# A change to a kernel

A Trainium2 kernel in raw Bass. Each change is traced through the code before it is run; then its result is given, and at the end why.

## The inputs

The reference program's inputs, by name, type and shape:

~~~text
x: float32 [8, 100, 256]
ctx_1024: float32 [8, 361, 256]
L0_xattn_Wq: float32 [256, 256]
L0_xattn_bq: float32 [256]
L0_xattn_Wk: float32 [256, 256]
L0_xattn_bk: float32 [256]
L0_xattn_Wv: float32 [256, 256]
L0_xattn_bv: float32 [256]
L0_xattn_Wp: float32 [256, 256]
L0_xattn_bp: float32 [256]
L0_ffn_ln_gamma: float32 [256]
L0_ffn_ln_beta: float32 [256]
L0_ffn_router_w: float32 [8, 256]
L0_ffn_gate_up_w: float32 [8, 1536, 256]
L0_ffn_down_w: float32 [8, 256, 768]
L0_ffn_shared_gate_up_w: float32 [512, 256]
L0_ffn_shared_down_w: float32 [256, 256]
L1_xattn_W: float32 [256, 256]
L1_xattn_b: float32 [256]
L1_ffn_router_w: float32 [8, 256]
L1_ffn_w1: float32 [8, 256, 1024]
L1_ffn_b1: float32 [8, 1024]
L1_ffn_w2: float32 [8, 1024, 256]
L1_ffn_b2: float32 [8, 256]
~~~

## The kernel

This version passes the check below. Parts that the changes do not touch are left out, as marked.

~~~python
import math
from collections import namedtuple
from contextlib import ExitStack
import numpy as np
import concourse.bass as bass
from concourse import mybir
NB, TOK, C = 8, 100, 256
KEYS = 361
HEADS = 16
HD = C // HEADS
KC = 2
P = 128
NE = 8
KCH = 3
KR = -(-KEYS // KCH)
KLAST = KEYS - (KCH - 1) * KR
FF0 = 768
FFS = 256
GU = 2 * FF0
FC0 = FF0 // P
PARTS = 3
GUP = GU // PARTS
EW = KC * GU + FC0 * C
TOPK = 2
ROWS0 = P // 2
EDGES0 = NB * TOK // ROWS0
TILES = (TOPK * NB * TOK + NE * (ROWS0 - 1)) // ROWS0
STEPS = TILES // 2
# ... lines 29 to 39 stand in the diff
PAY = 2 * C
PIECES = NB
PW = 2 * TOK
PIECE_BANKS = (0, 1, 2, 6)
WARM = 16
EPS = 1e-5
Z_FIRST = NB - 2
MOMENTS = 3
BANK = 512
CAP = math.ceil(1.5 * NB * TOK / NE)
HALF = CAP // 2
CONST = [("ident", P), ("minus_half", 1), ("headmask", KC * KV), ("earlier", P), ("ones", P), ("expert_m", NB * NE),
         ("tile_edge", NE * (TILES // 2)), ("tile_no", TILES), ("halves_first", TILES), ("count", HALF), ("edges0", EDGES0),
         ("edges1", 2), ("token", NB)]
CONST_EARLY = P + 1 + KC * KV
CONST_AT = {}
_at = 0
for _n, _w in CONST:
    CONST_AT[_n] = (_at, _w)
    _at += _w
CONST_W = _at
def constants():
    c = {n: np.zeros((P, w), np.float32) for n, w in CONST}
# ... lines 63 to 70 stand in the diff
    c["expert_m"][:] = np.tile(np.arange(NE) - NE, NB)
    c["tile_edge"][:] = np.tile(ROWS0 * np.arange(TILES // 2), NE)
    c["tile_no"][:] = np.arange(TILES)
    c["halves_first"][:] = np.concatenate([np.arange(0, TILES, 2), np.arange(1, TILES, 2)])
    c["count"][:] = np.arange(HALF)
    c["edges0"][:] = ROWS0 * np.arange(1, EDGES0 + 1)
    c["edges1"][:] = HALF * np.arange(1, 3)
    c["minus_half"][:] = -0.5
    c["token"][:] = TOK * np.arange(NB)[None, :] + t[:, None] - NT
    return np.concatenate([c[n] for n, _ in CONST], axis=1)
def after(eng, sem, n):
    if isinstance(n, int) and n <= 0:
        return
    eng.wait_ge(sem, n)
Beat = namedtuple("Beat", "n half pair")
def beat(j, k):
    return Beat(2 * j + k, k % 2, j + k // 2)
SEMS = """
x0_in x2_in x_in consts_in consts2_in wq_in wk_in wv_in bias_in rows_in ctx_0 ctx_1 ctx_2 small_in experts_in
rows_stored
moments0 rstd0 shift0 xn_ready xn_transposed xnT_ready
kq_done kq_biased kq_max kq_centered kq_exp v_done kq_sum q_recip k_recip q_ready vr_ready
kv_done kvm_ready q_transposed qT_ready attn_done den_recip attn_scaled q_plus_bv o_ready o_transposed oT_ready
proj_done x_plus_bp x1_ready
moments1 rstd1 n2_ready scaled_by_gamma nrm_ready nrm_transposed nrmT_ready
zero_pad
logits_done centred exponentials routing_step gap gap_exp hots_ready rank_done rank_copied
# ... lines 98 to 109 left out
def two_layers(nc, x_d, ctx_d, proj_w_d, bias_d, rows_d, routers_d, shared_w_d, experts_d, wx_d, bx_d,
               w1_d, b1_d, w2_d, b2_d, consts_d, out_d):
    f32, u32, i32 = mybir.dt.float32, mybir.dt.uint32, mybir.dt.int32
    ACT, ALU, AX = mybir.ActivationFunctionType, mybir.AluOpType, mybir.AxisListType
    ds = bass.ds
    ctx = ExitStack()
    with ctx:
        def sb(name, cols, dt=f32, rows=P):
            return ctx.enter_context(nc.sbuf_tensor(name, [rows, cols], dt))
        s = Sems(*[ctx.enter_context(nc.semaphore(n)) for n in SEMS])
        xg_dram = nc.dram_tensor("rows_of_layer0", (NT, C), f32, kind="Internal").ap()
        yg_dram = nc.dram_tensor("results_by_slot0", (SLOTS, C), f32, kind="Internal").ap()
        xe_dram = nc.dram_tensor("rows_of_layer1", (NT, PAY), f32, kind="Internal").ap()
        out_rows = out_d.rearrange("n t c -> (n t) c")
        wres = sb("wres", NE * EW)
        YG = 3
        LATE = 2
        class Region:
            def __init__(self, lo, hi, over=wres):
                self.at, self.hi, self.over = lo, hi, over
            def take(self, cols, rows=P):
                ap = self.over[0:rows, self.at:self.at + cols]
                self.at += cols
                assert self.at <= self.hi
                return ap
        ra = Region((NE - LATE) * EW, NE * EW)
        proj_w = ra.take(4 * KC * C)
        bias4 = ra.take(4 * C)
        rows4 = ra.take(4 * C)
# ... lines 139 to 145 stand in the diff
        xn3 = rc.take(C, TOK)
        xn3T = [rc.take(KC * TOK) for _ in range(2)]
        pT = rc.take(KCH * TOK, KR)
        pcT = rc.take(KC * TOK)
        yg = [rc.take(TOPK * C, TOK) for _ in range(YG)]
        p_sb = [rc.take(KCH * KR, TOK) for _ in range(2)]
        pay = rc.take(NB * PAY, TOK)
        w1 = [rc.take(KC * FF1) for _ in range(WB)]
        w2 = [rc.take(FC1 * C) for _ in range(WB)]
        early = Region(0, 4 * 2 * PAY)
        xe = [early.take(2 * PAY, HALF) for _ in range(4)] + [rc.take(2 * PAY, HALF) for _ in range(NE - 4)]
        xeT = rc.take(KC * CAP)
        hidT = rc.take(FC1 * CAP)
        yT = rc.take(KC * CAP)
        y1 = [rc.take(2 * C, HALF) for _ in range(2)]
        later_ctx = [rc.take(KC * KEYS) for _ in range(4)]
        consts = sb("consts", CONST_W)
        def const(name, rows=P):
            at, w = CONST_AT[name]
            return consts[0:rows, at:at + w]
        x_sb = sb("x_sb", NB * C, rows=TOK)
        routers = sb("routers", 2 * KC * NE)
        b1 = sb("b1", NE * FC1)
        b2 = sb("b2", NE * KC)
        bx = sb("bx", KC)
        others = ExitStack()
        def other(name, cols, rows=P):
# ... lines 173 to 181 left out
        free_a = sb("rest_of_others", NB * C + 2 * KC * NT + KC * 2 * FFS + KC * C - CH * GUP)
        xg = [sb(f"xg{h}", C) for h in range(2)]
        xgT = sb("xgT", KC * P)
        h_sb = sb("h_sb", FF0)
        hT = sb("hT", FF0)
        y_sb = [sb(f"y_sb{h}", C) for h in range(2)]
        free_b = sb("rest_of_work", work.shape[1] - 4 * C - KC * P - 2 * FF0)
        rf = Region(0, free_a.shape[1], free_a)
        wx = rf.take(KC * C)
        wxx = rf.take(KC * C)
        cT = [rf.take(KC * KEYS)] + later_ctx + later_ctx[0:3]
        b_row = rf.take(C, TOK)
        rg = Region(0, free_b.shape[1], free_b)
        w_nat = rg.take(KC * C)
        wide_b = rg.take(KC * TOK)
        bw = rg.take(KC)
        sh_sg = [work[:, work.shape[1] - (k + 1) * PW:work.shape[1] - k * PW] for k in range(4)]
        rt = Region(2 * C, 4 * C + KC * P + 2 * FF0, work)
        places = rt.take(TOPK * NB * ROWS0, TOK)
        tile_hot = rt.take(TOPK * NB * TILES, TOK)
        beyond = rt.take(TOPK * NB * EDGES0, TOK)
        pick12 = rt.take(TOPK * NB * NE, TOK)
        places1 = places[:, 0:NB * HALF]
        slot_hot = tile_hot[:, 0:NB * 4 * NE]
        rs = Region(0, work.shape[1], work)
        xnT = rs.take(KC * KR)
        q_sb = rs.take(C, TOK)
        q_bv = rs.take(C, TOK)
        qT = rs.take(KC * TOK)
        kvm = rs.take(KC * KV)
        o1 = rs.take(C, TOK)
        o_sb = rs.take(C, TOK)
        oT = rs.take(KC * TOK)
        xbp = rs.take(C, TOK)
        n2 = rs.take(C, TOK)
# ... lines 217 to 223 stand in the diff
        rstd0 = sb("rstd0", NB, rows=TOK)
        shift0 = sb("shift0", NB, rows=TOK)
        bn = {i: sb(f"bn{i}", 6, rows=TOK) for i in (1, 3, 4)}
        mv = {i: sb(f"mv{i}", 2, rows=TOK) for i in (1, 3, 4)}
        ve = {i: sb(f"ve{i}", 1, rows=TOK) for i in (1, 3, 4)}
        rstd = {i: sb(f"rstd{i}", 1, rows=TOK) for i in (1, 3, 4)}
        p_max = sb("p_max", 1, rows=TOK)
        p_neg = sb("p_neg", 1, rows=TOK)
        p_sum = [sb(f"p_sum{i}", 1, rows=TOK) for i in range(2)]
        p_rec = [sb(f"p_rec{i}", 1, rows=TOK) for i in range(2)]
        be = {n: sb("rt_" + n, NB * NE, rows=TOK) for n in "cent exp probs eq eqm masked half slothot".split()}
        hot12 = sb("hot12", TOPK * NB * NE, rows=TOK)
        be["hot1"], be["hot2"] = hot12[:, 0:NB * NE], hot12[:, NB * NE:]
        tb = {n: sb("rt_" + n, NB, rows=TOK) for n in "max sum rec idx top1 top2 gap egap gden g1 g2 pos halfno".split()}
        pairs = {n: sb("rt_" + n, TOPK * NB, rows=TOK) for n in "rank tile place tilen".split()}
        PAD = NB // 2
        sums = [sb(f"choices{w}", (PAD + NB + 2) * NE, rows=TOK) for w in (1, 2, 4, 8)]
        def blocks(w, first, n):
            return sums[w][:, first * NE:(first + n) * NE]
        hots = blocks(0, PAD + 1, NB + 1)
        over_edge = sb("over_edge", NE * (TILES // 2))
        tiles_n = sb("tiles_n", NE)
        tiles_scan = sb("tiles_scan", NE)
        first_tile = sb("first_tile", NE)
        index0 = sb("index0", STEPS, u32)
        zero8 = sb("zero8", NE)
# ... lines 250 to 255 left out
        psum = ctx.enter_context(nc.psum_tensor("psum", [P, 8 * BANK], f32))
        def bank(n, cols=BANK, rows=P, at=0):
            return psum[0:rows, n * BANK + at:n * BANK + at + cols]
        ident = const("ident")
        def split(ap, n):
            return ap.rearrange("p (n m) -> p n m", n=n)
        def each(ap, m):
            return ap.unsqueeze(2).to_broadcast([ap.shape[0], ap.shape[1], m])
# ... lines 264 to 267 left out
        def row(t, n, w=C):
# ... lines 269 to 299 left out
        def _(sp):
            def load_weights(n, sem):
                at = slice(n * KC * C, (n + 1) * KC * C)
# ... lines 303 to 368 left out
        def _(pool):
            def tt(out, a, b, op):
                return nc.gpsimd.tensor_tensor(out, a, b, op)
            def inverse_deviation(kind, n, steps, rstd_sem):
                after(pool, steps, MOMENTS * (n + 1))
                tt(rstd[kind][:, :], ve[kind][:, :], const("minus_half", TOK), ALU.pow).then_inc(rstd_sem, 1)
            def first_deviations(lo, hi):
                after(pool, s.moments0, 2 * hi + 1 + lo // 2)
                tt(rstd0[:, lo:hi], ve0[:, lo:hi], const("minus_half", TOK).to_broadcast([TOK, hi - lo]), ALU.pow).then_inc(s.rstd0, 1)
            def beat_a(t):
                a, b, c, d = stages(t, 4)
                if b is not None:
                    after(pool, s.q_recip, b + 1)
                    after(pool, s.q_transposed, b)
                    tt(split(q_sb, HEADS), split(kqe[0:TOK, 3 * C:4 * C], HEADS), each(q_r[:, :], HD), ALU.mult).then_inc(s.q_ready, 1)
                if c is not None:
                    after(pool, s.x1_ready, c)
                    tt(xbp, row(x_sb, c), rows4[0:TOK, C:2 * C], ALU.add).then_inc(s.x_plus_bp, 1)
                if b is not None:
                    after(pool, s.o_ready, b)
                    pool.wait_ge(s.q_ready, b + 1)
                    tt(q_bv, q_sb, rows4[0:TOK, 0:C], ALU.add).then_inc(s.q_plus_bv, 1)
                if d is not None:
                    after(pool, s.n2_ready, d + 1)
                    tt(n2, n2, rows4[0:TOK, 2 * C:3 * C], ALU.mult).then_inc(s.scaled_by_gamma, 1)
                    after(pool, s.xn_transposed, d + 1)
                    pool.wait_ge(s.scaled_by_gamma, d + 1)
                    tt(row(rows_sb, d), n2, rows4[0:TOK, 3 * C:4 * C], ALU.add).then_inc(s.nrm_ready, 1)
                if a is not None:
                    after(pool, s.kq_max, a + 1)
                    tt(split(kq, 4 * HEADS), split(kq, 4 * HEADS), each(kq_m[:, :], HD), ALU.subtract).then_inc(s.kq_centered, 1)
                if a == 0:
                    first_deviations(2, 4)
                if a == 2:
                    first_deviations(4, NB)
                if c is not None:
                    inverse_deviation(1, c, s.moments1, s.rstd1)
            after(pool, s.consts_in, 16)
            first_deviations(0, 2)
            for t in range(NB + 3):
                if t == 1:
                    after(pool, s.rows_in, 64)
                beat_a(t)
            after(pool, s.nrmT_ready, NB)
            for h in range(2):
                nc.gpsimd.memset(xg[h][:, :], 0.0).then_inc(s.zero_pad, 1)
            pool.wait_ge(s.zero_pad, 10)
            pool.wait_ge(s.rows_stored, 16 * NB)
            pool.wait_ge(s.index_ready, 1)
            for n in range(STEPS):
                after(pool, s.xg_transposed, n - 1)
                nc.gpsimd.indirect_dma_start(
                    out=xg[n % 2][:, :], out_offset=None, in_=xg_dram,
                    in_offset=bass.IndirectOffsetOnAxis(ap=index0[:, n:n + 1], axis=0),
                    bounds_check=NT - 1, oob_is_err=False).then_inc((s.xg_even, s.xg_odd)[n % 2], 16)
            after(pool, s.y_even, 16 * (STEPS // 2 + 1))
            after(pool, s.y_odd, 16 * (STEPS // 2 + 1))
            after(pool, s.down_done, STEPS)
            def gather(n):
                after(pool, s.x2_ready, n - YG + 1)
                for k in range(TOPK):
                    nc.gpsimd.indirect_dma_start(
                        out=yg[n % YG][:, k * C:(k + 1) * C], out_offset=None, in_=yg_dram,
                        in_offset=bass.IndirectOffsetOnAxis(ap=slots0[:, k * NB + n:k * NB + n + 1], axis=0)
                    ).then_inc((s.yg_0, s.yg_1, s.yg_2)[n % YG], 16)
            gather(0)
            gather(1)
            for t in range(-1, NB + 2):
                a, b, o = stages(t, 3)
                nxt = t + 1
                if nxt < NB:
                    inverse_deviation(3, nxt, s.moments3, s.rstd3)
                if o is not None:
                    inverse_deviation(4, o, s.moments4, s.rstd4)
                if nxt < NB:
                    after(pool, s.xn3_ready, nxt + 1)
# ... lines 445 to 468 left out
        def _(act):
# ... lines 470 to 494 left out
            def load_table(func):
                nc.scalar.activation(tb["egap"][0:1, 0:1], const("minus_half", 1), func)
            def beat_a(t):
                a, b, c, d = stages(t, 4)
                if b is not None:
# ... lines 500 to 504 left out
                    copy(qT, bank(5, KC * TOK)).then_inc(s.qT_ready, 1)
# ... lines 506 to 515 left out
                if a is not None:
# ... lines 517 to 519 left out
                    nc.scalar.activation(kqe, kq, ACT.Exp).then_inc(s.kq_exp, 1)
# ... lines 521 to 565 left out
            def context_rows(n):
                after(act, s.cn_done, n + 1)
                after(act, s.pc_done, n - 2)
                full = (KCH - 1) * C
                copy(c_nat[n % 3][:, 0:full], bank(2, full, KR))
# ... lines 571 to 578 left out
            def beat_c(t):
# ... lines 580 to 592 left out
                if b is not None:
                    after(act, s.p_transposed, b + 1)
                    after(act, s.pc_done, b)
                    full = (KCH - 1) * TOK
                    copy(pT[:, 0:full], bank(1, full, KR))
# ... lines 598 to 628 left out
        def _(dve):
            def tt(out, a, b, op):
                return nc.vector.tensor_tensor(out, a, b, op)
            def reduce(out, in_, op):
                return nc.vector.tensor_reduce(out, in_, AX.X, op)
            def moments(kind, n, src, steps, scale=None):
# ... lines 635 to 639 left out
                    nc.vector.tensor_scalar(ve[kind][:, :], mv[kind][:, 1:2], EPS, None, ALU.add).then_inc(steps, 1)
                else:
                    nc.vector.tensor_scalar(ve[kind][:, :], mv[kind][:, 1:2], *scale, ALU.mult, ALU.add).then_inc(steps, 1)
            def normalise(kind, n, out, src, rstd_sem):
                dve.wait_ge(rstd_sem, n + 1)
                return nc.vector.tensor_scalar(out, src, mv[kind][:, 0:1], rstd[kind][:, :], ALU.subtract, ALU.mult)
            def first_moments(lo, hi):
                done = 2 * lo + lo // 2 if lo < 4 else 10
                for n in range(lo, hi):
                    nc.vector.bn_stats(bn0[:, 6 * n:6 * (n + 1)], row(x_sb, n)).then_inc(s.moments0, 1)
                dve.wait_ge(s.moments0, done + hi - lo)
                for n in range(lo, hi):
                    nc.vector.bn_aggr(mv0[:, 2 * n:2 * (n + 1)], bn0[:, 6 * n:6 * (n + 1)]).then_inc(s.moments0, 1)
                dve.wait_ge(s.moments0, done + 2 * (hi - lo))
                nc.vector.tensor_scalar(ve0[:, lo:hi], split(mv0[:, :], NB)[:, lo:hi, 1], EPS, None, ALU.add).then_inc(s.moments0, 1)
            def first_norms(lo, hi):
                dve.wait_ge(s.rstd0, 1 + lo // 2)
                if lo > 0:
                    nc.vector.scalar_tensor_tensor(shift0[:, lo:hi], split(mv0[:, :], NB)[:, lo:hi, 0], -1.0, rstd0[:, lo:hi],
                                                   ALU.mult, ALU.mult).then_inc(s.shift0, 1)
                    return
                for n in range(lo, hi):
                    nc.vector.tensor_scalar(row(rows_sb, n), row(x_sb, n), mv0[:, 2 * n:2 * n + 1], rstd0[:, n:n + 1],
                                            ALU.subtract, ALU.mult).then_inc(s.xn_ready, 1)
            for t in ctxT:
                nc.vector.memset(split(t, KC)[:, :, KEYS:KCH * KR], 0.0).then_inc(s.zero_pad, 1)
            nc.vector.memset(split(xnT, KC)[:, :, TOK:KR], 0.0).then_inc(s.zero_pad, 1)
            for t in sums[:3]:
                nc.vector.memset(t[:, :], 0.0).then_inc(s.zero_pad, 1)
            nc.vector.memset(zero8[:, :], 0.0).then_inc(s.zero_pad, 1)
            after(dve, s.x0_in, 16)
            first_moments(0, 2)
            first_norms(0, 2)
            after(dve, s.bias_in, 16)
            after(dve, s.consts_in, 16)
            def shared_hidden(i):
                p, g = i // KC, i % KC
                after(dve, s.sh_silu, i + 1)
                tt(sh_hT[:, g * NT + p * PW:g * NT + (p + 1) * PW], sh_sg[i % 4], bank(PIECE_BANKS[i % 4], PW, at=C), ALU.mult).then_inc(s.sh_hid, 1)
            def shared_sum(n):
                after(dve, s.sh_down_done, n + 1)
                tt(row(x_sb, n), bank(SHARED_BANKS[n % 4], C, TOK), row(x_sb, n), ALU.add).then_inc(s.x1s_ready, 1)
            def beat_a(t):
                a, b, c, d = stages(t, 4)
                if a == 1:
                    first_norms(2, 4)
                if a == 3:
                    first_norms(4, NB)
                if b is not None:
                    after(dve, s.kq_exp, b + 1)
                    reduce(kq_s[:, :], split(kqe, 4 * HEADS), ALU.add).then_inc(s.kq_sum, 1)
                    dve.wait_ge(s.kq_sum, b + 1)
# ... lines 692 to 711 stand in the diff
                if d is not None:
                    after(dve, s.nrm_ready, d)
                    normalise(1, d, n2, row(x_sb, d), s.rstd1).then_inc(s.n2_ready, 1)
                if a is not None:
                    after(dve, s.kq_done, a + 1)
                    tt(kq, bank(0, 4 * C, KR), bias4[0:KR, :], ALU.add).then_inc(s.kq_biased, 1)
                    dve.wait_ge(s.kq_biased, a + 1)
                    reduce(kq_m[:, :], split(kq, 4 * HEADS), ALU.max).then_inc(s.kq_max, 1)
                if a == 0:
                    after(dve, s.x2_in, 16)
                    first_moments(2, 4)
                if a == 2:
                    after(dve, s.x_in, 16)
                    first_moments(4, NB)
                if b is not None:
                    after(dve, s.kv_done, b + 1)
                    tt(kvm, bank(6, KC * KV), const("headmask"), ALU.mult).then_inc(s.kvm_ready, 1)
                if c is not None:
                    after(dve, s.proj_done, c + 1)
                    after(dve, s.x_plus_bp, c + 1)
                    tt(row(x_sb, c), bank(3, C, TOK, at=C), xbp, ALU.add).then_inc(s.x1_ready, 1)
                    dve.wait_ge(s.x1_ready, c + 1)
                    moments(1, c, row(x_sb, c), s.moments1, (1.0 + EPS, EPS * EPS))
                if t == NB + 1:
                    for i in range(2):
                        shared_hidden(i)
            for t in range(NB + 3):
                beat_a(t)
            after(dve, s.consts2_in, 16)
            steps = [0]
            def then(ins):
                steps[0] += 1
                ins.then_inc(s.routing_step, 1)
                dve.wait_ge(s.routing_step, steps[0])
            def by_token(n):
                return split(be[n][:, :], NB)
            def probabilities(layer, at):
                after(dve, s.logits_done, NB * (layer + 1))
                logits = split(bank(at[0], NB * NE, TOK, at=at[1]), NB)
                then(reduce(tb["max"][:, :], logits, ALU.max))
                tt(by_token("cent"), logits, each(tb["max"][:, :], NE), ALU.subtract).then_inc(s.centred, 1)
                after(dve, s.exponentials, layer + 1)
                then(reduce(tb["sum"][:, :], by_token("exp"), ALU.add))
                then(nc.vector.reciprocal(tb["rec"][:, :], tb["sum"][:, :]))
                then(tt(by_token("probs"), by_token("exp"), each(tb["rec"][:, :], NE), ALU.mult))
            expert_m = split(const("expert_m", TOK), NB)
            def first_largest(src, top, hot):
                then(reduce(tb[top][:, :], by_token(src), ALU.max))
                then(tt(by_token("eq"), by_token(src), each(tb[top][:, :], NE), ALU.is_equal))
                then(tt(by_token("eqm"), by_token("eq"), expert_m, ALU.mult))
# ... lines 762 to 769 left out
            probabilities(0, LOGITS0)
            first_largest("probs", "top1", "hot1")
            then(nc.vector.scalar_tensor_tensor(be["masked"][:, :], be["hot1"][:, :], -4.0, be["probs"][:, :], ALU.mult, ALU.add))
# ... lines 773 to 782 left out
            then(tt(split(pick12, TOPK), bank(4, NB * NE, TOK).unsqueeze(1).to_broadcast([TOK, TOPK, NB * NE]), split(hot12[:, :], TOPK), ALU.mult))
            then(tt(split(over_edge[:, :], NE), each(bank(4, NE, P, at=NB * NE), TILES // 2), split(const("tile_edge"), NE), ALU.is_gt))
            then(reduce(rank, by_choice(pick12), ALU.add))
            then(reduce(tiles_n[:, :], split(over_edge[:, :], NE), ALU.add))
            then(tt(by_choice(beyond), each(rank, EDGES0), const("edges0", TOK).unsqueeze(1).to_broadcast([TOK, TOPK * NB, EDGES0]), ALU.is_ge))
# ... lines 788 to 790 left out
            then(nc.vector.scalar_tensor_tensor(place, tile, -float(ROWS0), rank, ALU.mult, ALU.add))
            then(tt(by_choice(pick12), by_choice(hot12[:, :]), first_tile[0:TOK, :].unsqueeze(1).to_broadcast([TOK, TOPK * NB, NE]), ALU.mult))
            then(reduce(tilen, by_choice(pick12), ALU.add))
            then(tt(tilen, tilen, tile, ALU.add))
            then(tt(by_choice(tile_hot), each(tilen, TILES), const("halves_first", TOK).unsqueeze(1).to_broadcast([TOK, TOPK * NB, TILES]), ALU.is_equal))
            tt(by_choice(places), each(place, ROWS0), const("count", TOK)[:, 0:ROWS0].unsqueeze(1).to_broadcast([TOK, TOPK * NB, ROWS0]),
               ALU.is_equal).then_inc(s.onehots_ready, 1)
            per_choice = tile_hot.rearrange("p (k n m) -> p k n m", k=TOPK, n=NB)
            tt(per_choice, per_choice, const("token", TOK).unsqueeze(1).unsqueeze(3).to_broadcast([TOK, TOPK, NB, TILES]), ALU.mult).then_inc(s.onehots_ready, 1)
            then(tt(split(tile_cmp[:, :], TILES), each(const("tile_no", 1), NE),
                    tiles_scan[0:1, :].unsqueeze(1).to_broadcast([1, TILES, NE]), ALU.is_ge))
            then(reduce(tile_expert[:, :], split(tile_cmp[:, :], TILES), ALU.add))
            nc.vector.tensor_scalar(tile_off[:, :], tile_expert[:, :], float(NE - 1), float(EW), ALU.min, ALU.mult).then_inc(s.tile_off, 1)
            nc.vector.scalar_tensor_tensor(slots0[:, :], tilen, float(ROWS0), place, ALU.mult, ALU.add).then_inc(s.slots_ready, 1)
# ... lines 805 to 816 left out
            def tile(i):
                if not is_int(i, STEPS - 1):
                    off = offset(dve, step_of(i, 1), 1)
                for j in range(PARTS):
                    after(dve, s.silu_done, PARTS * i.n + j + 1)
                    tt(h_sb[:, j * C:(j + 1) * C], h_sb[:, j * C:(j + 1) * C], bank(j, C, at=C), ALU.mult).then_inc(s.h_ready, 1)
# ... lines 823 to 840 left out
            def combine(n):
                y = yg[n % YG]
                after(dve, (s.yg_0, s.yg_1, s.yg_2)[n % YG], 32 * (n // YG + 1))
                nc.vector.scalar_tensor_tensor(row(x_sb, n), y[:, 0:C], tb["g1"][:, n:n + 1], row(x_sb, n),
                                               ALU.mult, ALU.add).then_inc(s.comb1, 1)
                dve.wait_ge(s.comb1, n + 1)
                nc.vector.scalar_tensor_tensor(row(x_sb, n), y[:, C:2 * C], tb["g2"][:, n:n + 1], row(x_sb, n),
                                               ALU.mult, ALU.add).then_inc(s.x2_ready, 1)
# ... lines 849 to 853 left out
            def beat_c(t):
# ... lines 855 to 857 left out
                if b is not None:
                    after(dve, s.p_ready, b + 1)
                    nc.vector.reciprocal(p_rec[b % 2][:, :], p_sum[b % 2][:, :]).then_inc(s.p_recip, 1)
                if o is not None:
# ... lines 862 to 864 left out
                    nc.vector.scalar_tensor_tensor(x3(o), bank(7, C, TOK, at=C), p_rec[o % 2][:, :], row(x_sb, o),
                                                   ALU.mult, ALU.add).then_inc(s.x3_ready, 1)
# ... lines 867 to 870 left out
                if a is not None:
# ... lines 872 to 875 left out
                    nc.vector.tensor_scalar(p_neg[:, :], p_max[:, :], -1.0 / math.sqrt(C), None, ALU.mult).then_inc(s.neg_max, 1)
# ... lines 877 to 880 left out
            then(nc.vector.reciprocal(tb["g1"][:, :], tb["gden"][:, :]))
            then(tt(tb["g2"][:, :], tb["egap"][:, :], tb["g1"][:, :], ALU.mult))
# ... lines 883 to 892 left out
            then(tt(pick12[:, 0:NB * NE], be["hot1"][:, :], bank(4, NB * NE, TOK), ALU.mult))
            then(reduce(pos, split(pick12[:, 0:NB * NE], NB), ALU.add))
            then(tt(split(be["half"][:, 0:2 * NB], NB), each(pos, 2), const("edges1", TOK).unsqueeze(1).to_broadcast([TOK, NB, 2]), ALU.is_ge))
            then(reduce(half, split(be["half"][:, 0:2 * NB], NB), ALU.add))
            then(nc.vector.scalar_tensor_tensor(pos, half, -float(HALF), pos, ALU.mult, ALU.add))
            then(tt(split(be["half"][:, 0:2 * NB], NB), each(half, 2), const("count", TOK)[:, 0:2].unsqueeze(1).to_broadcast([TOK, NB, 2]), ALU.is_equal))
            then(tt(pick12.rearrange("p (n e m) -> p n e m", n=NB, e=NE), split(be["hot1"][:, :], NB).unsqueeze(3).to_broadcast([TOK, NB, NE, 2]),
                    split(be["half"][:, 0:2 * NB], NB).unsqueeze(2).to_broadcast([TOK, NB, NE, 2]), ALU.mult))
            hots1 = slot_hot.rearrange("p (n w h) -> p n w h", n=NB, w=2)
            for w, value in enumerate((const("token", TOK), tb["top1"][:, :])):
                last = tt(hots1[:, :, w], split(pick12, NB), each(value, 2 * NE), ALU.mult)
            last.then_inc(s.onehots_ready, 1)
            tt(split(places1, NB), each(pos, HALF), const("count", TOK).unsqueeze(1).to_broadcast([TOK, NB, HALF]), ALU.is_equal).then_inc(s.onehots_ready, 1)
# ... lines 906 to 917 left out
                                            ALU.add).then_inc(s.yT_ready, 1)
            def result1(e):
                after(dve, s.yT_transposed, e + 1)
                after(dve, (s.y1_even, s.y1_odd)[e % 2], 32 * (e // 2))
                for m in range(2):
                    last = nc.vector.scalar_tensor_tensor(y1[e % 2][:, m * C:(m + 1) * C], bank(6, C, HALF, at=m * C),
                                                          slot_w[:, 2 * e + m:2 * e + m + 1], xe_part(e, m, C, PAY), ALU.mult, ALU.add)
                last.then_inc(s.y1_ready, 1)
            dve.wait_ge(s.small_in, 16 * 3)
            dve.wait_ge(s.slots_ready, 2)
            next_rows1(0)
            for e in range(NE):
                if e > 0:
                    result1(e - 1)
                if e + 1 < NE:
                    next_rows1(e + 1)
                down1(e)
            result1(NE - 1)
        @block.tensor
        def _(pe):
            mm, tr = nc.tensor.matmul, nc.tensor.transpose
            def weight(n, k):
                return proj_w[:, (n * KC + k) * C:(n * KC + k + 1) * C]
            def keys(n, k, c):
                return split(ctxT[n % 3], KC)[:, k, c * KR:(c + 1) * KR]
            def transpose_rows(bank_no, src, rows=TOK):
                for g in range(KC):
                    last = tr(bank(bank_no, rows, at=g * rows), src[:, g * P:(g + 1) * P], ident[0:rows, 0:rows])
                return last
            pe.wait_ge(s.zero_pad, 8)
            wide = (PAD + NB + 2) * NE
            for _ in range(WARM):
                mm(bank(0, wide, wide), sums[0][:, :], sums[1][:, :], start=True, stop=True)
            pe.wait_ge(s.wk_in, 16)
            def values(n, c3):
                for k in range(KC):
                    last = mm(bank(2, C, KR, at=c3 * C), keys(n, k, c3), weight(2, k), start=k == 0, stop=k == KC - 1)
                return last
            def logits(which, n, at):
                for k in range(KC):
                    last = mm(bank(at[0], NE, TOK, at=at[1] + n * NE), rowsT[:, k * NT + n * TOK:k * NT + (n + 1) * TOK],
                              routers[:, (which * KC + k) * NE:(which * KC + k + 1) * NE], start=k == 0, stop=k == KC - 1)
                last.then_inc(s.logits_done, 1)
            def first_rows(n):
                after(pe, s.xn_ready, n + 1)
                after(pe, s.nrmT_ready, n - 4)
                transpose_rows(4, row(rows_sb, n)).then_inc(s.xn_transposed, 1)
            def normed_logits(e):
                if e is not None:
                    after(pe, s.attn_scaled, min(e + 3, NB))
                    after(pe, s.nrmT_ready, e + 1)
                    logits(0, e, LOGITS0)
            def attention(b):
                if b is not None:
                    after(pe, s.kvm_ready, b + 1)
# ... lines 973 to 979 stand in the diff
                if a is not None:
                    after(pe, ctx_half(a), 16 * (a // 3 + 1))
                    after(pe, s.kq_biased, a)
                    for c3 in range(KCH):
                        for k in range(KC):
                            mm(bank(0, C, KR, at=c3 * C), keys(a, k, c3), weight(1, k), start=k == 0, stop=k == KC - 1)
                        if a == 0 and c3 == 1:
                            after(pe, s.consts_in, 16)
                            first_rows(0)
                    if a == 0:
                        after(pe, s.wq_in, 16)
                    after(pe, s.xnT_ready, a + 1)
                    for k in range(KC):
                        last = mm(bank(0, C, KR, at=KCH * C), xnT[:, k * KR:(k + 1) * KR], weight(0, k), start=k == 0, stop=k == KC - 1)
                    last.then_inc(s.kq_done, 1)
                    if a == 0:
                        after(pe, s.wv_in, 16)
                if t == NB:
                    shared_up(0)
                    shared_up(1)
                if b is not None:
                    after(pe, s.vr_ready, b + 1)
                if a is not None:
                    values(a, 0)
                if b is not None:
# ... lines 1005 to 1012 stand in the diff
                    transpose_rows(5, q_sb).then_inc(s.q_transposed, 1)
                if a is not None:
                    values(a, 1)
                if c is not None:
                    after(pe, s.o_ready, c + 1)
                    after(pe, s.qT_ready, min(c + 2, NB))
                    transpose_rows(5, o_sb).then_inc(s.o_transposed, 1)
                if t + 1 < NB:
                    first_rows(t + 1)
                if a is not None:
                    after(pe, s.x1_ready, a - 2)
                    values(a, 2).then_inc(s.v_done, 1)
                if t == NB:
                    normed_logits(e)
                if a is None:
                    attention(b)
                if c is not None:
                    if c == 0:
                        after(pe, s.rows_in, 64)
                    after(pe, s.oT_ready, c + 1)
                    after(pe, s.x1_ready, c)
                    for k in range(KC):
                        last = mm(bank(3, C, TOK, at=C), oT[:, k * TOK:(k + 1) * TOK], weight(3, k), start=k == 0, stop=k == KC - 1)
                    last.then_inc(s.proj_done, 1)
                if t == NB + 1:
                    shared_up(2)
# ... lines 1039 to 1048 left out
            def shared_up(i):
# ... lines 1050 to 1053 left out
                if i == 2:
                    after(pe, s.vr_ready, NB)
                    after(pe, s.kvm_ready, NB)
                after(pe, s.sh_hid, i - 3)
                after(pe, s.nrmT_ready, 2 * p + 2)
                for part in range(2):
                    for k in range(KC):
                        at = k * 2 * FFS + part * FFS + g * P
                        last = mm(bank(PIECE_BANKS[i % 4], PW, at=part * C), shared_w[:, at:at + P], rowsT[:, k * NT + p * PW:k * NT + (p + 1) * PW],
                                  start=k == 0, stop=k == KC - 1)
                last.then_inc(s.sh_up_done, 1)
            def shared_down(n):
                after(pe, s.sh_hid, min(KC * (n // 2 + 1) + (2 if n in (2, 3) else 0), PIECES))
                after(pe, s.x1s_ready, n - 3)
                for k in range(KC):
                    last = mm(bank(SHARED_BANKS[n % 4], C, TOK), sh_hT[:, k * NT + n * TOK:k * NT + (n + 1) * TOK],
# ... lines 1070 to 1074 left out
            def ranks(done):
                mm(bank(4, (NB + 1) * NE), const("ones", TOK), blocks(3, PAD, NB + 1), start=True, stop=False)
                last = mm(bank(4, (NB + 1) * NE), const("earlier", TOK), hots, start=False, stop=True)
# ... lines 1078 to 1090 left out
            for i in range(TOPK * NB):
                for half in range(2):
                    last = mm(bank(7)[half * ROWS0:(half + 1) * ROWS0, 0:STEPS], places[:, i * ROWS0:(i + 1) * ROWS0],
# ... lines 1094 to 1101 left out
            def gate_up(i):
                off = offset(pe, i, 0)
                after(pe, s.xgT_ready, i.n + 1)
                for j in range(PARTS):
                    if not is_int(i, 0):
                        after(pe, s.h_ready, PARTS * (i.n - 1) + j + 1)
                    for k in range(KC):
                        mm(bank(j, rows=ROWS0), xgT[:, k * P:k * P + ROWS0], gu_part(off, k, j), start=k == 0, stop=k == KC - 1)
                        after(pe, s.wt_gu, PARTS * KC * i.n + j * KC + k + 1)
                        last = mm(bank(j)[ROWS0:P], xgT[:, k * P + ROWS0:(k + 1) * P], wt[j * KC + k][:, :], start=k == 0, stop=k == KC - 1)
                    last.then_inc(s.gu_done, 1)
            def down(i):
# ... lines 1114 to 1116 left out
                for m in range(FC0):
                    if m % (FC0 // 2) == 0:
                        after(pe, (s.hT_first, s.hT_second)[m // (FC0 // 2)], i.n + 1)
                    mm(bank(5, C, ROWS0), hT[:, m * P:m * P + ROWS0], dn_part(off, m), start=m == 0, stop=m == FC0 - 1)
                    last = mm(bank(5, C)[ROWS0:P], hT[:, m * P + ROWS0:(m + 1) * P], wt[PARTS * KC + m // 2][:, m % 2 * C:(m % 2 + 1) * C],
# ... lines 1122 to 1142 left out
            def context_rows(n):
                after(pe, keys_in(n), 16 * (n // 4 + 1))
                after(pe, s.cn_ready, n)
                for c3 in range(KCH):
                    rows = KR if c3 < KCH - 1 else KLAST
                    for g in range(KC):
                        last = tr(bank(2, P, rows, at=c3 * C + g * P), cT[n][:, g * KEYS + c3 * KR:g * KEYS + c3 * KR + rows], ident)
                last.then_inc(s.cn_done, 1)
            def products_of_weights():
# ... lines 1152 to 1158 left out
                for g in range(KC):
                    for m in range(KC):
                        mm(bank(1, C, at=g * C), w_nat[:, m * C + g * P:m * C + (g + 1) * P], w_nat[:, m * C:(m + 1) * C],
                           start=m == 0, stop=m == KC - 1)
                for g in range(KC):
                    for m in range(KC):
                        mm(bank(6, 1, at=g), w_nat[:, m * C + g * P:m * C + (g + 1) * P], bx[:, m:m + 1], start=m == 0, stop=m == KC - 1)
                for m in range(KC):
                    last = mm(bank(6, P, TOK, at=C + m * P), wide_b[:, m * TOK:(m + 1) * TOK], ident, start=True, stop=True)
                last.then_inc(s.m_done, 1)
            def beat_c(t):
# ... lines 1170 to 1180 left out
                if o is not None:
                    after(pe, s.pcT_ready, o + 1)
                    after(pe, s.x3_ready, o)
                    for k in range(KC):
                        last = mm(bank(7, C, TOK, at=C), pcT[:, k * TOK:(k + 1) * TOK], wx[:, k * C:(k + 1) * C], start=k == 0, stop=k == KC - 1)
                    last.then_inc(s.out1_done, 1)
                if a is not None:
# ... lines 1188 to 1191 left out
                    for g in range(KC):
                        for k in range(KC):
                            last = mm(bank(5, TOK, at=g * TOK), wxx[:, k * C + g * P:k * C + (g + 1) * P], xn3T[a % 2][:, k * TOK:(k + 1) * TOK],
                                      start=k == 0, stop=k == KC - 1)
                    last.then_inc(s.qk_done, 1)
                if b is not None:
                    after(pe, s.p_ready, b + 1)
                    after(pe, s.pT_ready, b)
                    for c3 in range(KCH):
                        rows = KR if c3 < KCH - 1 else KLAST
                        last = tr(bank(1, TOK, rows, at=c3 * TOK), p_sb[b % 2][:, c3 * KR:c3 * KR + rows], ident[0:TOK, 0:TOK])
# ... lines 1203 to 1207 left out
                if a is not None:
                    after(pe, s.qkT_ready, KC * (a + 1))
                    after(pe, s.p_ready, a)
                    for k in range(KC):
                        last = mm(bank(6, KEYS, TOK), qkT[a % 2][:, k * TOK:(k + 1) * TOK], cT[a][:, k * KEYS:(k + 1) * KEYS],
                                  start=k == 0, stop=k == KC - 1)
                    last.then_inc(s.score_done, 1)
                if b is not None:
# ... lines 1216 to 1218 left out
                    for g in range(KC):
                        for c3 in range(KCH):
                            rows = KR if c3 < KCH - 1 else KLAST
                            last = mm(bank(7, TOK, at=g * TOK), c_nat[b % 3][0:rows, c3 * C + g * P:c3 * C + (g + 1) * P],
                                      pT[0:rows, c3 * TOK:(c3 + 1) * TOK], start=c3 == 0, stop=c3 == KCH - 1)
# ... lines 1224 to 1232 left out
            for n in range(NB):
                last = mm(bank(7, 4 * NE, HALF), places1[:, n * HALF:(n + 1) * HALF], slot_hot[:, n * 4 * NE:(n + 1) * 4 * NE],
# ... lines 1235 to 1251 left out
            for e in range(NE):
                after(pe, (s.w_0, s.w_1, s.w_2, s.w_3)[e % WB], 32 * (e // WB + 1))
                after(pe, s.xeT_ready, e + 1)
                for j8 in range(FC1):
                    after(pe, s.gelu_done, FC1 * e + j8 - 2)
                    for k in range(KC):
                        last = mm(bank(j8 % 3, CAP), w1[e % WB][:, k * FF1 + j8 * P:k * FF1 + (j8 + 1) * P], xeT[:, k * CAP:(k + 1) * CAP],
# ... lines 1259 to 1265 left out
                for j8 in range(FC1):
                    after(pe, s.gelu_done, FC1 * e + j8 + 1)
                    for g in range(KC):
                        last = mm(bank(3 + g, CAP), w2[e % WB][:, j8 * C + g * P:j8 * C + (g + 1) * P], hidT[:, j8 * CAP:(j8 + 1) * CAP],
# ... lines 1270 to 1275 left out
def kernel(**inputs):
# ... lines 1277 to 1284 left out
    arrays = {
# ... lines 1286 to 1288 left out
        "bias": wide(["L0_xattn_bk"] * KCH + ["L0_xattn_bq"]),
# ... lines 1290 to 1308 left out
~~~

## The check

Each version is built for the chip and then run in the instruction-level simulator with its race detector on. The run must end, and the outputs must be finite and agree with the reference within bounds. A version can fail by a data race, a semaphore race, a deadlock, NaN or inf, wrong values, a read of memory that it has not written, or a refusal by the build. The simulator fills memory that was never written with NaN and refuses most reads of bytes that still belong to an earlier tile. The race detector takes semaphore waits and drains, with what follows from them, as order. Queue order serves between TensorE's matmuls and transposes, except in the row-tile case below; on another engine it does not order a compute instruction's write after an earlier compute instruction's read, whatever the distance. It also counts as data races, when nothing orders them, two engines on one PSUM bank and 32-partition quadrant, reads included; two matmuls from different row tiles of one tiling mode into one bank and quadrant; and two Pool instructions in which different Q7 cores both read or both write the same 16 partitions, the cores being counted from each operand's start partition. A wait on an engine's compute instruction covers its earlier compute instructions. Most reads of SBUF or PSUM bytes last written under another tensor's name are refused, padding included.

## Change 1, to the kernel above

~~~diff
--- before.py
+++ after.py
@@ -29,11 +29,13 @@
 SLOTS = TILES * ROWS0
 FF1 = 1024
 FC1 = FF1 // P
-HG = HEADS // KC
-KV = P + HG
+HU = P // 2
+NG = C // HU
+HG = HU // HD
+KV = HU + HG
 NT = NB * TOK
 HT = NT // 2
-LOGITS0 = (7, KC * KV)
+LOGITS0 = (7, NG * KV)
 LOGITS1 = (3, C)
 SHARED_BANKS = (3, 5, 0, 1)
 WB = 4
@@ -63,8 +65,8 @@
     c["ident"][:] = np.eye(P)
     part_head = np.arange(P) // HD
     for g in range(KC):
-        c["headmask"][:, g * KV:g * KV + P] = part_head[:, None] == part_head[None, :]
-        c["headmask"][:, g * KV + P:(g + 1) * KV] = part_head[:, None] == np.arange(HG)[None, :]
+        c["headmask"][:, g * KV:g * KV + HU] = part_head[:, None] % HG == part_head[None, :HU]
+        c["headmask"][:, g * KV + HU:(g + 1) * KV] = part_head[:, None] % HG == np.arange(HG)[None, :]
     t = np.arange(P)
     c["earlier"][:] = (t[:, None] < t[None, :]) & (t[None, :] < TOK) & (t[:, None] < TOK)
     c["ones"][:] = 1.0
@@ -139,7 +141,7 @@
         ctxT = [ra.take(KC * KCH * KR) for _ in range(3)]
         kq = ra.take(4 * C, KR)
         kqe = ra.take(4 * C, KR)
-        vr = ra.take(KCH * KC * KV, KR)
+        vr = ra.take(KCH * NG * KV, KR)
         rc = Region(0, NE * EW)
         c_nat = [rc.take(KCH * C, KR) for _ in range(3)]
         qkT = [rc.take(KC * TOK) for _ in range(2)]
@@ -217,7 +219,7 @@
         kq_m = sb("kq_m", 4 * HEADS, rows=KR)
         kq_s = sb("kq_s", 4 * HEADS, rows=KR)
         q_r = sb("q_r", HEADS, rows=TOK)
-        den = sb("den", KC * HG, rows=TOK)
+        den = sb("den", NG * HG, rows=TOK)
         bn0 = sb("bn0", 6 * NB, rows=TOK)
         mv0 = sb("mv0", 2 * NB, rows=TOK)
         ve0 = sb("ve0", NB, rows=TOK)
@@ -692,20 +694,20 @@
                     after(dve, s.q_ready, b)
                     nc.vector.reciprocal(q_r[:, :], kq_s[0:TOK, KCH * HEADS:]).then_inc(s.q_recip, 1)
                     after(dve, s.kv_done, b)
-                    vr_v = split(vr, KCH * KC)
-                    nc.vector.reciprocal(vr_v[:, :, P:KV], split(kq_s[:, 0:KCH * HEADS], KCH * KC)).then_inc(s.k_recip, 1)
+                    vr_v = split(vr, KCH * NG)
+                    nc.vector.reciprocal(vr_v[:, :, HU:KV], split(kq_s[:, 0:KCH * HEADS], KCH * NG)).then_inc(s.k_recip, 1)
                     dve.wait_ge(s.k_recip, b + 1)
                     after(dve, s.v_done, b + 1)
-                    tt(vr_v[:, :, 0:P].rearrange("p c (h d) -> p c h d", h=HG),
-                       bank(2, KCH * C, KR).rearrange("p (c h d) -> p c h d", c=KCH * KC, h=HG),
-                       vr_v[:, :, P:KV].unsqueeze(3).to_broadcast([KR, KCH * KC, HG, HD]), ALU.mult).then_inc(s.vr_ready, 1)
+                    tt(vr_v[:, :, 0:HU].rearrange("p c (h d) -> p c h d", h=HG),
+                       bank(2, KCH * C, KR).rearrange("p (c h d) -> p c h d", c=KCH * NG, h=HG),
+                       vr_v[:, :, HU:KV].unsqueeze(3).to_broadcast([KR, KCH * NG, HG, HD]), ALU.mult).then_inc(s.vr_ready, 1)
                 if c is not None:
                     after(dve, s.attn_done, c + 1)
-                    num = split(bank(7, KC * KV, TOK), KC)
-                    nc.vector.reciprocal(split(den[:, :], KC), num[:, :, P:KV]).then_inc(s.den_recip, 1)
+                    num = split(bank(7, NG * KV, TOK), NG)
+                    nc.vector.reciprocal(split(den[:, :], NG), num[:, :, HU:KV]).then_inc(s.den_recip, 1)
                     dve.wait_ge(s.den_recip, c + 1)
-                    tt(split(o1, KC).rearrange("p g (h d) -> p g h d", h=HG), num[:, :, 0:P].rearrange("p g (h d) -> p g h d", h=HG),
-                       split(den[:, :], KC).unsqueeze(3).to_broadcast([TOK, KC, HG, HD]), ALU.mult).then_inc(s.attn_scaled, 1)
+                    tt(split(o1, NG).rearrange("p g (h d) -> p g h d", h=HG), num[:, :, 0:HU].rearrange("p g (h d) -> p g h d", h=HG),
+                       split(den[:, :], NG).unsqueeze(3).to_broadcast([TOK, NG, HG, HD]), ALU.mult).then_inc(s.attn_scaled, 1)
                     after(dve, s.q_plus_bv, c + 1)
                     dve.wait_ge(s.attn_scaled, c + 1)
                     tt(o_sb, o1, q_bv, ALU.add).then_inc(s.o_ready, 1)
@@ -973,7 +975,10 @@
                     after(pe, s.qT_ready, b + 1)
                     after(pe, s.attn_scaled, b)
                     for g in range(KC):
-                        last = mm(bank(7, KV, TOK, at=g * KV), qT[:, g * TOK:(g + 1) * TOK], kvm[:, g * KV:(g + 1) * KV], start=True, stop=True)
+                        for u in range(2):
+                            rows = slice(u * HU, (u + 1) * HU)
+                            last = mm(bank(7, KV, TOK, at=(2 * g + u) * KV), qT[rows, g * TOK:(g + 1) * TOK],
+                                      kvm[rows, g * KV:(g + 1) * KV], start=True, stop=True)
                     last.then_inc(s.attn_done, 1)
             def beat_a(t):
                 a, b, c, d, e = stages(t, 5)
@@ -1005,8 +1010,10 @@
                     for g in range(KC):
                         for c3 in range(KCH):
                             rows = KR if c3 < KCH - 1 else KLAST
-                            last = mm(bank(6, KV, at=g * KV), kqe[0:rows, c3 * C + g * P:c3 * C + (g + 1) * P],
-                                      vr[0:rows, (c3 * KC + g) * KV:(c3 * KC + g + 1) * KV], start=c3 == 0, stop=c3 == KCH - 1)
+                            for u in range(2):
+                                at = g * P + u * HU
+                                last = mm(bank(6, KV, at=g * KV)[u * HU:(u + 1) * HU], kqe[0:rows, c3 * C + at:c3 * C + at + HU],
+                                          vr[0:rows, (c3 * NG + 2 * g + u) * KV:(c3 * NG + 2 * g + u + 1) * KV], start=c3 == 0, stop=c3 == KCH - 1)
                     last.then_inc(s.kv_done, 1)
                     after(pe, s.q_ready, b + 1)
                     after(pe, s.oT_ready, b - 1)
~~~

### Trace

1. Hunks in order.
- Constants: HU = 64, NG = 256/64 = 4, HG = 64/16 = 4, KV = 68; `LOGITS0` = (7, 4·68).
- `headmask`: two blocks of 68 columns, with heads taken modulo 4.
- `vr`: 3·4·68 columns.
- `den`: 4·4 columns.
- VectorE: the views of `vr`, of bank 2 and of bank 7, plus `den` and `o1`, go by four units.
- `attention`: four matmuls of 64 rows each into bank 7, signalled by `attn_done`.
- KV product: per g and c3, two matmuls with 64 output partitions each into bank 6, signalled by `kv_done`.

2. Sizes. Before: HG = 8, KV = 136. `vr` was 3·2·136 = 816 and is now 3·4·68 = 816. `den` was 16 and stays 16. `LOGITS0` was at column 272 and stays at 4·68 = 272; the logits need 8·8 = 64 columns, so they end at 336 of 512. `headmask` shrinks from 272 to 136 columns, and `kvm` with it. `KV` is defined before `CONST` uses it. The width of `work` is in left-out lines, so whether `free_b` shrinks too cannot be read; nothing printed grows.

3. Mask. For partition p in block g, `part_head % HG` is (p//16) % 4, and columns 0..63 carry heads 0..3. Partition 70 has head 4, which becomes 0, and keeps columns 0..15 and sum column 64. In unit 2g+1 that is the right local head. The assignment widths are 64 and 4, matching 68. The mask is right.

4. `vr` on VectorE. `kq_s[:, 0:48]` splits into 12 groups of 4, and `vr_v[:, :, 64:68]` is [121, 12, 4]. The product takes `bank(2, 768, KR)` as (12, 4, 16), which is 768. Chunk c = c3·4 + unit covers columns c3·256 + unit·64, the order in which `values` writes. One PSUM input, one SBUF input. The waits `k_recip`, `v_done` and `kv_done` are unchanged. Shapes and order hold.

5. KV product. First trip g=0, c3=0, u=0: `kqe[0:121, 0:64]` stationary, output `bank(6, 68)[0:64]`, moving `vr[0:121, 0:68]`. u=1: `kqe[0:121, 64:128]`, output partitions 64:128, `vr` unit 1. Last: g=1, c3=2, u=1 reads `kqe` columns 704..767 and `vr` unit 11, ending at 816 exactly, with KLAST = 361 − 242 = 119 rows.
Could `start` of u=1 clear the open group of u=0? The zero region is the bank times the quadrants written: quadrants 0–1 for u=0 and 2–3 for u=1, so each group keeps its bits. g=1 starts in the same quadrants only after g=0 has stopped; only bits are cleared, and the data of columns 0..67 stays.
Could the two column halves collide? Both take contraction rows from partition 0 with 121 or 119 rows, so they are in the same row tile and in different column tiles. The Trainium skill's page on PSUM lets different column tiles access one bank on disjoint partitions at the same time. This product is sound.

6. `kvm`. `tt(kvm, bank(6, KC * KV), const("headmask"), ...)` reads 136 columns on 128 partitions, all written by step 5: halves u=0 and u=1 cover 0..127, g=0 and g=1 cover columns 0..67 and 68..135. `kv_done` sits on the last matmul of the queue, which completes in issue order. No unwritten bytes.

7. `attention`. With g=0:
- u=0: `qT[0:64, 0:100]` stationary, `kvm[0:64, 0:68]` moving, output `bank(7, 68, 100, at=0)`.
- u=1: `qT[64:128, 0:100]`, `kvm[64:128, 0:68]`, output at=68, partitions 0..99.
With g=1: outputs at 136 and 204, the last ending at 272.
Operand legality: both operands of u=1 start at partition 64, an allowed row start, and the output starts at partition 0. Each matmul has start and stop both true, columns are disjoint, and a later start clears bits only. The arithmetic is right: unit 2g+u gets q of its 64 channels times its own 64-row block.

8. Does anything order u=0 and u=1 in bank 7? The contraction rows decide the row tile: partitions 0–63 for u=0, 64–127 for u=1. Both have K = 64 and 100 output partitions, so the tiling mode is the same, with two different row tiles. Both outputs lie on partitions 0..99 of bank 7, that is quadrants 0 to 3. Between the two `mm` calls the printed loop has no wait and no `then_inc`; only the fourth matmul raises `attn_done`. The waits before the loop, `kvm_ready`, `qT_ready` and `attn_scaled`, concern other engines.
Disjoint columns do not help: the PSUM page of the Trainium skill says that row tiles of one tiling mode writing one bank and quadrant raise the collision error, with 1004 at four or more fp32 columns per matmul, and here there are 68. Queue order, enough for ordinary TensorE pairs, is excepted exactly across row tiles of one tiling mode in one bank and quadrant. The old form used the whole 128 rows, so it had one row tile. The pair is therefore an unordered access to one bank and quadrant, repeated u=0/u=1/u=0/u=1 for every sample.

9. Bank 7 neighbours. `logits(0, e, LOGITS0)` writes at 272 and above with K = 128, another tiling mode; its start clears bits in bank 7, but no attention group is open across it, since each is a single matmul. VectorE's `num` reads 272 columns after `attn_done`. `o1` splits into 4 units of (4, 16), and `den` [100, 4, 4] matches `num[:, :, 64:68]`. These places add nothing.

10. Weighing. Values, sizes and semaphores come out consistent, and no wait was removed, so neither a hang nor wrong shapes is expected. The KV product is safe as column tiles. The one fault is in `attention`: two row tiles write the same quadrants of bank 7 with nothing between them, in the first sample and on every schedule. The forecast is a data race reported at the first attention pair.

Verdict before the run: it fails with a data race (chance of passing: 4 in 100).

### Result

The version failed with a data race.

~~~text
PsumBankConflict: PSUM bank conflict (core 0): PE WRITE(psum) and the earlier PE WRITE(psum) both use PSUM bank 7, partitions 0-31, and nothing orders them: the earlier instruction is PE instruction #65 and engine PE is only synchronized with PE instructions through #58. PSUM collision: two Tensor Engine matmuls from different row tiles (stationary operands at SBUF partitions 0 and 64, tiling mode 64x128) write the same PSUM bank quadrant (partitions 0-99 and 0-99) without ordering. The PE array runs different row tiles of one tiling mode concurrently; on trn2 this is NRT error 1004 (PSUM_COLLISION) at 4 or more fp32 columns per matmul and silently wrong sums at 1-2 columns.
Prior Instruction I-2605 :  PE Matmult wait:S[qT_ready]>=1 out=[dt.float32@psum_set+3584:[[4096, 100], [1, 68]]] in=[dt.float32@work_set+954:[[3584, 64], [1, 68]], dt.float32@work_set+754:[[3584, 64], [1, 100]]] start_tensor_calc=True stop_tensor_calc=True tile_size=(64, 128) tile_position=(0, 0) 
Current Instruction I-2606 :  PE Matmult out=[dt.float32@psum_set+3652:[[4096, 100], [1, 68]]] in=[dt.float32@work_set+230330:[[3584, 64], [1, 68]], dt.float32@work_set+230130:[[3584, 64], [1, 100]]] start_tensor_calc=True stop_tensor_calc=True tile_size=(64, 128) tile_position=(64, 0) 
~~~

## Trying a fix

Step 8 found this fault: I-2605 (u=0, tile_position (0, 0)) and I-2606 (u=1, (64, 0)), both tile_size (64, 128), write bank 7, partitions 0-99, unordered. A completion wait between row tiles can separate them; grouping by `u` needs one such wait per sample.

~~~diff
--- before.py
+++ after.py
@@ -93,5 +93,5 @@
 moments0 rstd0 shift0 xn_ready xn_transposed xnT_ready
 kq_done kq_biased kq_max kq_centered kq_exp v_done kq_sum q_recip k_recip q_ready vr_ready
-kv_done kvm_ready q_transposed qT_ready attn_done den_recip attn_scaled q_plus_bv o_ready o_transposed oT_ready
+kv_done kvm_ready q_transposed qT_ready attn_upper attn_done den_recip attn_scaled q_plus_bv o_ready o_transposed oT_ready
 proj_done x_plus_bp x1_ready
 moments1 rstd1 n2_ready scaled_by_gamma nrm_ready nrm_transposed nrmT_ready
@@ -975,9 +975,12 @@
                     after(pe, s.qT_ready, b + 1)
                     after(pe, s.attn_scaled, b)
-                    for g in range(KC):
-                        for u in range(2):
-                            rows = slice(u * HU, (u + 1) * HU)
+                    for u in range(2):
+                        rows = slice(u * HU, (u + 1) * HU)
+                        for g in range(KC):
                             last = mm(bank(7, KV, TOK, at=(2 * g + u) * KV), qT[rows, g * TOK:(g + 1) * TOK],
                                       kvm[rows, g * KV:(g + 1) * KV], start=True, stop=True)
+                        if u == 0:
+                            last.then_inc(s.attn_upper, 1)
+                            pe.wait_ge(s.attn_upper, b + 1)
                     last.then_inc(s.attn_done, 1)
             def beat_a(t):
~~~

The wait orders both u=0 matmuls before either u=1 matmul. From one sample to the next, `attn_scaled` follows `attn_done`, so the reverse switch is ordered too. `attn_upper` rises once per sample and is waited for each time, and its wait depends only on matmuls already issued, so no deadlock arises. The left-out construction of `Sems` likely takes the new name. A later fault hidden by the first remains the main risk. Chance of passing: 90 in 100.

The patched version passed the check.

The pass bears out the cause and shows that the left-out definition of `Sems`, a guess in the forecast, takes the new name; the patched version was not run on a chip. The patch cures the fault: both row tiles still write bank 7, now one after the other. It gives up their overlap within a sample and spends one semaphore. The regrouping by `u` and the wait were only tested together.

## Why change 1 failed

The deciding rule is stated by the message and by the Trainium skill's PSUM page: different row tiles of one tiling mode may not write one bank and quadrant unordered. Before the change each matmul of `attention` contracted all 128 rows, so there was one row tile and queue order was enough.

The hazard is real on a trn2 chip: the message names error 1004 at four or more fp32 columns per matmul, and here there are 68. That was not run for this kernel.

The trace in hindsight. Step 8 decided it and holds: the clash it placed in the first sample is the one the run reported. Recounted: 3·4·68 = 816 columns of `vr`, 4·68 = 272 for `LOGITS0`, logits ending at 336, and the last `kqe` slice starting at 512 + 128 + 64 = 704. Step 5's acceptance of the column tiles in bank 6 agrees with the patched version, which keeps those matmuls, and its pass bears out the mask and `vr` layout. Step 2 left the width of `work` open because its lines are left out; the patched version builds and passes with the `kvm` of change 1.

To carry over. When a matmul's contraction is split into partition slices such as 0–63 and 64–127, check whether the pieces write the same PSUM bank and quadrant with no wait between them for the earlier piece's completion. Splitting the output partitions into column tiles from one row tile is a different and permitted case.
